# A change to a kernel

A Trainium2 kernel in Tile for eight cores. Each change is traced through the code before it is run; then its result is given, and at the end why.

## The inputs

From the reference program:

~~~python
kernel_name = 'mk_prb_d1_jaxref_r4_aa847f'
_drawn_inputs = setup_float32
def setup_float32(seed: int=0):
    np.random.seed(seed)
    _w = jnp.asarray
    def _L0_attn_setup():
        import jax, jax.numpy as jnp
        import numpy as np
        import math
        THETA = 500.0
        SCALE = 1.0
        NUM_HEADS = 16
        def apply_rope(t, theta=THETA, scale=SCALE):
            D = t.shape[-1]
            L = t.shape[-2]
            half = D // 2
            freqs = 1.0 / theta ** (jnp.arange(half, dtype=jnp.float32) / half)
            angles = scale * jnp.arange(L, dtype=jnp.float32)[:, None] * freqs[None, :]
            cos = jnp.cos(angles)
            sin = jnp.sin(angles)
            t1, t2 = (t[..., :half], t[..., half:])
            return jnp.concatenate([t1 * cos - t2 * sin, t1 * sin + t2 * cos], axis=-1)
        key = jax.random.key(0)
        k1, k2, k3 = jax.random.split(key, 3)
        B, L, Dm = (2, 1024, 256)
        x = jax.random.normal(k1, (B, L, Dm), dtype=jnp.float32)
        w_qkv = jax.random.normal(k2, (Dm, 3 * Dm), dtype=jnp.float32) * (1.0 / math.sqrt(Dm))
        b_qkv = jnp.zeros((3 * Dm,), dtype=jnp.float32)
        w_out = jax.random.normal(k3, (Dm, Dm), dtype=jnp.float32) * (1.0 / math.sqrt(Dm))
        b_out = jnp.zeros((Dm,), dtype=jnp.float32)
        return {'x': x, 'w_qkv': w_qkv, 'b_qkv': b_qkv, 'w_out': w_out, 'b_out': b_out}
    _L0_attn_in = _L0_attn_setup()
    def _L0_ffn_setup():
        import jax, jax.numpy as jnp
        import numpy as np
        B, S, D, T = (4, 1024, 256, 8)
        key = jax.random.key(0)
        k1, k2, k3, k4 = jax.random.split(key, 4)
        x = jax.random.normal(k1, (B, S, D), dtype=jnp.float32)
        tile_sigs = jax.random.normal(k2, (T, D), dtype=jnp.float32)
        bound = 1.0 / np.sqrt(D)
        W = jax.random.uniform(k3, (T, D, D), minval=-bound, maxval=bound, dtype=jnp.float32)
        b = jax.random.uniform(k4, (T, D), minval=-bound, maxval=bound, dtype=jnp.float32)
        return {'x': x, 'tile_sigs': tile_sigs, 'W': W, 'b': b}
    _L0_ffn_in = _L0_ffn_setup()
    _d = {'L0_attn_x': _L0_attn_in['x'], 'L0_attn_w_qkv': _L0_attn_in['w_qkv'], 'L0_attn_b_qkv': _L0_attn_in['b_qkv'], 'L0_attn_w_out': _L0_attn_in['w_out'], 'L0_attn_b_out': _L0_attn_in['b_out'], 'L0_ffn_tile_sigs': _L0_ffn_in['tile_sigs'], 'L0_ffn_W': _L0_ffn_in['W'], 'L0_ffn_b': _L0_ffn_in['b']}
    _x0 = _d['L0_attn_x']
    _d['L0_attn_x'] = jax.random.normal(jax.random.fold_in(jax.random.key(0), 1), (2, 2048, 256), dtype=_x0.dtype)
    del _x0
    return _d
def setup_float32(seed=0):
    import zlib
    import numpy as np
    out = dict(_drawn_inputs(seed))
    spreads = {'L0_attn_b_qkv': (0.0, 0.1), 'L0_attn_b_out': (0.0, 0.1)}
    factors = {}
    for name, (base, spread) in spreads.items():
        noise = np.random.default_rng([zlib.crc32(name.encode()), seed]).standard_normal(out[name].shape)
        drawn = base * np.exp(spread * noise) if base else spread * noise
        out[name] = jnp.asarray(drawn.astype(out[name].dtype))
    for name, factor in factors.items():
        out[name] = (out[name] * factor).astype(out[name].dtype)
    return out
def setup_inputs():
    return {k: jnp.asarray(v).astype(jnp.bfloat16) for k, v in setup_float32(0).items()}
~~~

## The kernel

This version passes the check below.

~~~python
import numpy as np
import ml_dtypes
from contextlib import ExitStack
import concourse.bass as bass
import concourse.tile as tile
from concourse import mybir
from concourse.replica_groups import get_cc_xor_peer_info
dt = mybir.dt
A = mybir.AluOpType
AF = mybir.ActivationFunctionType
BF = dt.bfloat16
F32 = dt.float32
PSUM = bass.MemoryType.PSUM
ET = mybir.EngineType
L = 2048
D = 256
H = 16
NCH = 4
QB = 256
NQB = 2
def input_shard_spec():
    return {"L0_attn_x": ("core_a", None, None)}
def _rope_table():
    half = 8
    freqs = (1.0 / np.float32(500.0) ** (np.arange(half, dtype=np.float32) / np.float32(half))).astype(np.float32)
    ang = (np.arange(L, dtype=np.float32)[:, None] * freqs[None, :]).astype(np.float32)
    cos, sin = np.cos(ang), np.sin(ang)
    i = np.arange(128) % 8
    blk = (np.arange(128) % 32) // 8
    tab = np.empty((NCH, 128, 512), np.float32)
    for g in range(NCH):
        tok = np.concatenate([g * 512 + 4 * np.arange(128) + j for j in range(4)])
        c, s = cos[tok].T[i], sin[tok].T[i]
        b = blk[:, None]
        tab[g] = np.where(b < 2, c, np.where(b == 2, s, -s))
    return tab.astype(ml_dtypes.bfloat16)
def _rope_sum():
    m = np.zeros((128, 128), np.float32)
    for s in range(4):
        for i in range(8):
            for ob, ibs in ((0, (0, 3)), (1, (1, 2)), (2, (1, 2)), (3, (0, 3))):
                for ib in ibs:
                    m[32 * s + 8 * ib + i, 32 * s + 8 * ob + i] = 1.0
    return m.astype(ml_dtypes.bfloat16)
def kernel(tc, ins, outs):
    nc = tc.nc
    x = ins["L0_attn_x"][0]
    wqkv = ins["L0_attn_w_qkv"]
    bqkv = ins["L0_attn_b_qkv"]
    wout = ins["L0_attn_w_out"]
    bout = ins["L0_attn_b_out"]
    sigs = ins["L0_ffn_tile_sigs"]
    W = ins["L0_ffn_W"]
    fb = ins["L0_ffn_b"]
    out = outs[0]
    tk_d = nc.inline_tensor(_rope_table(), name="ropetab")
    cm = np.zeros((128, 256), np.float32)
    cm[:, 0:128] = np.eye(128)
    cm = cm.astype(ml_dtypes.bfloat16)
    cm[:, 128:256] = _rope_sum()
    cm_d = nc.inline_tensor(cm, name="cmats")
    iota_d = nc.inline_tensor(np.tile(np.arange(8, dtype=np.float32), (128, 1)), name="iota8")
    with ExitStack() as es:
        cp = es.enter_context(tc.tile_pool(name="const", bufs=1))
        wk = es.enter_context(tc.tile_pool(name="work", bufs=2))
        pp = es.enter_context(tc.tile_pool(name="pbuf", bufs=4))
        ps = es.enter_context(tc.tile_pool(name="ps", bufs=2, space=PSUM))
        pa = es.enter_context(tc.tile_pool(name="pa", bufs=2, space=PSUM))
        pacc = es.enter_context(tc.tile_pool(name="pacc", bufs=1, space=PSUM))
        def aux(shape=(128, 512), dtype=F32):
            return pa.tile(list(shape), dtype, name="aux", tag="aux")
        pid = nc.sync.partition_id()
        xs = [cp.tile([128, 4, D], BF, name=f"xs{g}") for g in range(NCH)]
        tk = [cp.tile([128, 512], BF, name=f"tk{g}") for g in range(NCH)]
        chunk = [(pid + g) % 4 for g in range(NCH)]
        def load_x(g):
            nc.sync.dma_start(out=xs[g][:], in_=x[bass.ds(chunk[g] * 512, 512), :].rearrange("(p j) d -> p j d", j=4))
        def load_tk(g):
            nc.sync.dma_start(out=tk[g][:], in_=tk_d[bass.ds(chunk[g], 1), :, :][0])
        cmt = cp.tile([128, 256], BF, name="cmt")
        ident = cmt[:, 0:128]
        rsum = cmt[:, 128:256]
        wq_s = cp.tile([128, 2, 768], BF, name="wq_s")
        bq1 = cp.tile([1, 768], BF, name="bq1")
        load_x(0)
        nc.scalar.dma_start(out=wq_s[:], in_=wqkv[:, :].rearrange("(c p) n -> p c n", p=128))
        nc.scalar.dma_start(out=cmt[:], in_=cm_d[:, :])
        load_tk(0)
        nc.sync.dma_start(out=bq1[:], in_=bqkv[:].unsqueeze(0))
        ones = cp.tile([128, 128], BF, name="ones_s")
        nc.vector.memset(ones[:], 1.0)
        mhalf = cp.tile([128, 4], F32, name="mhalf")
        nc.gpsimd.memset(mhalf[:], -0.5)
        for g in range(1, NCH):
            load_x(g)
            load_tk(g)
        sg_s = cp.tile([8, D], BF, name="sg_s")
        nc.sync.dma_start(out=sg_s[:], in_=sigs[:, :])
        iota = cp.tile([128, 8], F32, name="iota_s")
        nc.sync.dma_start(out=iota[:], in_=iota_d[:, :])
        wo = cp.tile([128, 2, D], BF, name="wo")
        nc.sync.dma_start(out=wo[:], in_=wout[:, :].rearrange("(c p) n -> p c n", p=128))
        w2 = cp.tile([128, 2, 8, D], BF, name="w2")
        for c in range(2):
            nc.sync.dma_start(out=w2[:, c], in_=W[:, c * 128:(c + 1) * 128, :].rearrange("t p e -> p t e"))
        fb_s = cp.tile([128, 8 * D], BF, name="fb_s")
        bo_s = cp.tile([128, D], BF, name="bo_s")
        bo1 = cp.tile([1, D], BF, name="bo1")
        vt = [cp.tile([128, 4, H, 32], BF, name=f"vt{g}") for g in range(NCH)]
        kT = [cp.tile([128, 4, 512], BF, name=f"kT{g}") for g in range(NCH)]
        qT = [cp.tile([128, 512], BF, name=f"qT{c}") for c in range(4)]
        xnT = [cp.tile([128, 2, 512], BF, name=f"xnT{g}") for g in range(NCH)]
        mv0 = cp.tile([128, 4, 2], F32, name="mv0")
        bcol = cp.tile([128, 8], F32, name="bcol")
        wE = cp.tile([128, 2, 2, H, 2, 16], BF, name="wE")
        bE = cp.tile([1, 2, H, 2, 16], BF, name="bE")
        def dup_view(t, off):
            return t[:, off:off + 256].rearrange("p (h i) -> p h i", h=H).unsqueeze(2).to_broadcast([t.shape[0], H, 2, 16])
        for dc in range(2):
            nc.vector.tensor_copy(wE[:, dc, 1], dup_view(wq_s[:, dc], 256))
            nc.scalar.copy(wE[:, dc, 0], dup_view(wq_s[:, dc], 0))
        for w in range(2):
            nc.gpsimd.tensor_copy(bE[:, w], dup_view(bq1, 256 * w))
        wEf = wE[:].rearrange("p c w h a i -> p c w (h a i)")
        bEf = bE[:].rearrange("p w h a i -> p w (h a i)")
        def ln(g, fast):
            st = wk.tile([128, 4, 6], F32, name="st")
            mv = mv0 if g == 0 else wk.tile([128, 4, 2], F32, name="mv")
            for j in range(4):
                nc.vector.bn_stats(st[:, j], xs[g][:, j])
            for j in range(4):
                nc.vector.bn_aggr(mv[:, j], st[:, j])
            ve = wk.tile([128, 4], F32, name="ve")
            nc.gpsimd.tensor_scalar(ve[:], mv[:, :, 1], 1.0, 1e-5, A.mult, A.add)
            rstd = wk.tile([128, 4], F32, name="rstd")
            nc.gpsimd.tensor_tensor(rstd[:], ve[:], mhalf[:], A.pow)
            xn = wk.tile([128, 4, D], BF, name="xn")
            if fast:
                for j in range(4):
                    nc.vector.tensor_scalar(xn[:, j], xs[g][:, j], mv[:, j, 0:1], rstd[:, j:j + 1], A.subtract, A.mult)
            else:
                nm = wk.tile([128, 4], F32, name="nm")
                nc.gpsimd.tensor_tensor(nm[:], mv[:, :, 0], rstd[:], A.mult)
                nc.gpsimd.tensor_scalar(nm[:], nm[:], -1.0, 0.0, A.mult, A.add)
                for j in range(4):
                    nc.gpsimd.tensor_scalar(xn[:, j], xs[g][:, j], rstd[:, j:j + 1], nm[:, j:j + 1], A.mult, A.add)
            return xn
        def transp(dst, src):
            tp = aux((128, 2, 4, 128), BF)
            for c in range(2):
                for j in range(4):
                    nc.tensor.transpose(tp[:, c, j], src[:, j, c * 128:(c + 1) * 128], ident)
            nc.vector.tensor_copy(dst[:].rearrange("p c t -> p (c t)"), tp[:].rearrange("p c j t -> p (c j t)"))
        def proj_k(g, c):
            kp = aux()
            for dc in range(2):
                nc.tensor.matmul(kp[:], wEf[:, dc, 1, 128 * c:128 * (c + 1)], xnT[g][:, dc], start=dc == 0, stop=dc == 1)
            nc.vector.scalar_tensor_tensor(kT[g][:, c], kp[:], bcol[:, 4 + c:5 + c], tk[g][:], A.add, A.mult)
        def proj_q(c):
            qp = aux()
            for dc in range(2):
                nc.tensor.matmul(qp[:], wEf[:, dc, 0, 128 * c:128 * (c + 1)], xnT[0][:, dc], start=dc == 0, stop=dc == 1)
            qu = wk.tile([128, 512], BF, name="qu")
            nc.vector.scalar_tensor_tensor(qu[:], qp[:], bcol[:, c:c + 1], tk[0][:], A.add, A.mult)
            q2 = aux()
            nc.tensor.matmul(q2[:], rsum, qu[:], start=True, stop=True)
            if c < 2:
                nc.scalar.copy(qT[c][:], q2[:])
            else:
                nc.vector.tensor_copy(qT[c][:], q2[:])
        def proj_v(g, jp):
            vp = aux((128, 2, 256))
            for jj in range(2):
                j = 2 * jp + jj
                for dc in range(2):
                    nc.tensor.matmul(vp[:, jj], xnT[g][:, dc, j * 128:(j + 1) * 128], wq_s[:, dc, 512:768], start=dc == 0, stop=dc == 1)
            nc.vector.tensor_copy(vt[g][:, 2 * jp:2 * jp + 2, :, 0:16], vp[:].rearrange("p j (h i) -> p j h i", h=H))
        def vones(g):
            nc.gpsimd.memset(vt[g][:, :, :, 16:32], 1.0)
        def bias_cols():
            bp = aux((128, 8))
            for w in range(2):
                for c in range(4):
                    nc.tensor.matmul(bp[:, 4 * w + c:4 * w + c + 1], bEf[:, w, 128 * c:128 * (c + 1)], ones[0:1, 0:1], start=True, stop=True)
            nc.vector.tensor_copy(bcol[:], bp[:])
        base = cp.tile([128, 4, D], F32, name="base")
        oh = cp.tile([128, 4, 8], F32, name="oh")
        sT = cp.tile([128, 2, 8], BF, name="sT")
        xT = cp.tile([128, 2, 512], BF, name="xT")
        nmean = cp.tile([128, 4], F32, name="nmean")
        ssum = cp.tile([128, 8], F32, name="ssum")
        def ffn_sign():
            nc.gpsimd.memset(fb_s[:], 0.0)
            nc.gpsimd.memset(bo_s[:], 0.0)
            nc.sync.dma_start(out=fb_s[0:1, :], in_=fb[:, :].flatten().unsqueeze(0))
            nc.sync.dma_start(out=bo1[:], in_=bout[:].unsqueeze(0))
            sgn = wk.tile([8, D], BF, name="sgn")
            sgl = wk.tile([8, D], BF, name="sgl")
            nc.vector.tensor_scalar(sgn[:], sg_s[:], 0.0, None, A.is_gt)
            nc.vector.tensor_scalar(sgl[:], sg_s[:], 0.0, None, A.is_lt)
            nc.vector.tensor_tensor(sgn[:], sgn[:], sgl[:], A.subtract)
            sp = aux((128, 2, 8), BF)
            for c in range(2):
                nc.tensor.transpose(sp[:, c], sgn[:, c * 128:(c + 1) * 128], ident[0:8, 0:8])
            nc.vector.tensor_copy(sT[:], sp[:])
        def ffn_route():
            rp = aux((128, 5, 8))
            for c in range(2):
                nc.tensor.matmul(rp[:, 4], ones[:], sT[:, c], start=c == 0, stop=c == 1)
            for j in range(4):
                for c in range(2):
                    nc.tensor.matmul(rp[:, j], xT[:, c, j * 128:(j + 1) * 128], sT[:, c], start=c == 0, stop=c == 1)
            nc.vector.tensor_copy(ssum[:], rp[:, 4])
            nc.vector.tensor_scalar(nmean[:], mv0[:, :, 0], -1.0, None, A.mult)
            for j in range(4):
                sc = wk.tile([128, 8], F32, name="sc")
                nc.vector.scalar_tensor_tensor(sc[:], ssum[:], nmean[:, j:j + 1], rp[:, j], A.mult, A.add)
                m8 = wk.tile([128, 8], F32, name="m8")
                i8 = wk.tile([128, 8], dt.uint32, name="i8")
                nc.vector.max_with_indices(m8[:], i8[:], sc[:])
                fi = wk.tile([128, 1], F32, name="fi")
                nc.vector.tensor_copy(fi[:], i8[:, 0:1])
                nc.vector.tensor_scalar(oh[:, j], iota[:], fi[:], None, A.is_equal)
        def ffn_part(j, q):
            yp = aux((128, 2, 256))
            t0 = 2 * q
            for dc in range(2):
                nc.tensor.matmul(yp[:], xnT[0][:, dc, j * 128:(j + 1) * 128], w2[:, dc, t0:t0 + 2], start=dc == 0, stop=False)
            nc.tensor.matmul(yp[:], ones[:], fb_s[:, t0 * 256:(t0 + 2) * 256], start=False, stop=True)
            for u in range(2):
                t = t0 + u
                prev = xs[0][:, j] if t == 0 else base[:, j]
                nc.vector.scalar_tensor_tensor(base[:, j], yp[:, u], oh[:, j, t:t + 1], prev, A.mult, A.add)
        def out_bias():
            bvp = aux((128, 2))
            for c in range(2):
                nc.tensor.matmul(bvp[:, c:c + 1], bq1[:, 512 + 128 * c:640 + 128 * c], ones[0:1, 0:1], start=True, stop=True)
            bvc = wk.tile([128, 2], BF, name="bvc")
            nc.vector.tensor_copy(bvc[:], bvp[:])
            bop = aux((1, 256))
            for c in range(2):
                nc.tensor.matmul(bop[:], bvc[:, c:c + 1], wo[:, c], start=c == 0, stop=c == 1)
            nc.vector.tensor_tensor(bo_s[0:1, :], bop[:], bo1[:], A.add)
        def attn_unit(b, g, c, jp, sp):
            sc = ps.tile([128, 1024], F32, name="slot", tag="slot")
            for t in range(2):
                for u in range(2):
                    s = 2 * sp + u
                    j = 2 * jp + t
                    nc.tensor.matmul(
                        sc[:, u * 512 + t * 256:u * 512 + (t + 1) * 256],
                        kT[g][32 * s:32 * s + 32, c, j * 128:(j + 1) * 128],
                        qT[c][32 * s:32 * s + 32, b * QB:(b + 1) * QB],
                        start=True, stop=True, tile_position=(32 * s, 0))
            p = pp.tile([128, 1024], BF, name="pexp")
            nc.scalar.activation(p[:], sc[:], AF.Exp, scale=0.25)
            return p
        def attn_pv(acc, p, b, g, c, jp, sp):
            for t in range(2):
                for u in range(2):
                    s = 2 * sp + u
                    j = 2 * jp + t
                    nc.tensor.matmul(
                        acc[32 * s:32 * s + 32, c * 256:(c + 1) * 256],
                        vt[g][:, j, 4 * c + s],
                        p[:, u * 512 + t * 256:u * 512 + (t + 1) * 256],
                        start=(g == 0 and jp == 0 and t == 0 and c % 2 == 0),
                        stop=(g == NCH - 1 and jp == 1 and t == 1),
                        tile_position=(0, 32 * s), skip_group_check=True)
        oN = {}
        def norm_c(acc, b, c):
            aS = wk.tile([128, 256], BF, name="aS")
            nc.vector.tensor_copy(aS[:], acc[:, c * 256:(c + 1) * 256])
            tp = aux((128, 2, 128), BF)
            for h in range(2):
                nc.tensor.transpose(tp[:, h], aS[:, h * 128:(h + 1) * 128], ident)
            tv = tp[:].rearrange("p h (s e) -> p h s e", s=4)
            rl = wk.tile([128, 2, 4], F32, name="rl")
            nc.vector.reciprocal(rl[:], tv[:, :, :, 16])
            if c == 0:
                oN[b] = wk.tile([128, 2, 4, 4, 16], BF, name="oN")
            nc.vector.tensor_tensor(oN[b][:, :, c], tv[:, :, :, 0:16], rl[:].unsqueeze(3).to_broadcast([128, 2, 4, 16]), A.mult)
        oT = {}
        def back_t(b, cc):
            tp = aux((128, 2, 128), BF)
            for h in range(2):
                nc.tensor.transpose(tp[:, h], oN[b][:, h, 2 * cc:2 * cc + 2].rearrange("p c s i -> p (c s i)"), ident)
            if cc == 0:
                oT[b] = wk.tile([128, 2, 2, 128], BF, name="oT")
            nc.vector.tensor_copy(oT[b][:, cc], tp[:])
        res = [cp.tile([128, 2, D], BF, name=f"res{b}") for b in range(NQB)]
        recv = [cp.tile([128, 8, 2 * D], BF, name=f"recv{b}") for b in range(NQB)]
        ov = out.rearrange("b l d -> (b l) d").rearrange("(r p j) d -> p r j d", r=8, j=4)
        def out_proj(b):
            op = aux((128, 2, 256))
            for t in range(2):
                for cc in range(2):
                    nc.tensor.matmul(op[:, t], oT[b][:, cc, t], wo[:, cc], start=cc == 0, stop=False)
                nc.tensor.matmul(op[:, t], ones[:], bo_s[:], start=False, stop=True)
                nc.vector.tensor_tensor(res[b][:, t], op[:, t], base[:, 2 * b + t], A.add)
        def send(b):
            with tc.collective(replica_groups=[list(range(8))], shared_outs=[recv[b][:]], sems=1, stream=f"s{b}") as cc:
                for arm in tc.SwitchCoreId([ET.Pool, ET.SP]):
                    rank = arm.logical % 8
                    node = arm.node_id_4
                    if rank:
                        peer = get_cc_xor_peer_info(arm.logical, rank, node_id_4=node)
                        cc.remote_dma(recv[b][:, rank], res[b][:].rearrange("p t d -> p (t d)"), remote_sem=cc.sems[0],
                                      pid=peer.peer_pid, routing_id=peer.peer_routing_id, dma_engine_mask=peer.peer_dma_mask)
                    else:
                        cc.wait_entry_barrier(synchronizes=[])
                        nc.sync.dma_start(out=ov[:, 0, 2 * b:2 * b + 2, :], in_=res[b][:])
                        tot = 0
                        for r in range(1, 8):
                            tot += bin(get_cc_xor_peer_info(arm.logical + r, r, node_id_4=node).peer_dma_mask).count("1")
                        cc.wait_inc(cc.sems[0], tot, acquire=[recv[b][:]])
                        nc.sync.dma_start(out=ov[:, 1:8, 2 * b:2 * b + 2, :],
                                          in_=recv[b][:, 1:8].rearrange("p r (t d) -> p r t d", t=2))
        xn0 = ln(0, True)
        transp(xnT[0], xn0)
        bias_cols()
        proj_k(0, 0)
        proj_q(0)
        vones(0)
        steps = []
        def chunk_steps(g):
            box = {}
            steps.append(lambda: box.update(xn=ln(g, False)))
            steps.append(lambda: vones(g))
            steps.append(lambda: transp(xnT[g], box["xn"]))
            for c in range(4):
                steps.append(lambda c=c: proj_k(g, c))
                if c % 2:
                    steps.append(lambda c=c: proj_v(g, c // 2))
        units = [(b, g, c, jp, sp) for b in range(NQB) for g in range(NCH) for c in range(4) for jp in range(2) for sp in range(2)]
        pend = []
        acc = {}
        def retire(item):
            p, uu = item
            b, g, c, jp, sp = uu
            if b not in acc:
                acc[b] = pacc.tile([128, 1024], F32, name="acc")
            attn_pv(acc[b], p, *uu)
            if g == NCH - 1 and jp == 1 and sp == 1:
                norm_c(acc[b], b, c)
                if c % 2:
                    back_t(b, c // 2)
                if c == 3:
                    out_proj(b)
                    send(b)
        for n, uu in enumerate(units):
            b, g, c, jp, sp = uu
            if b == 0 and g == 0 and jp == 0 and sp == 0:
                if c == 0:
                    proj_v(0, 0)
                    proj_v(0, 1)
                    for cn in range(1, 4):
                        steps.append(lambda c=cn: proj_k(0, c))
                        steps.append(lambda c=cn: proj_q(c))
                    chunk_steps(1)
            if b == 0 and g < 3 and g > 0 and c == 0 and jp == 0 and sp == 0:
                chunk_steps(g + 1)
            if b == 0 and g == 3 and c == 0 and jp == 0 and sp == 0:
                steps.append(ffn_sign)
                steps.append(lambda: transp(xT, xs[0]))
                steps.append(out_bias)
                steps.append(ffn_route)
                for j in range(4):
                    for q in range(4):
                        steps.append(lambda j=j, q=q: ffn_part(j, q))
            p = attn_unit(*uu)
            pend.append((p, uu))
            if len(pend) > 2:
                retire(pend.pop(0))
            if steps:
                steps.pop(0)()
            last_of_chunk = b == 0 and g < 3 and c == 3 and jp == 1 and sp == 1
            last_of_c = b == 0 and g == 0 and jp == 1 and sp == 1
            if last_of_chunk:
                while steps:
                    steps.pop(0)()
        while pend:
            retire(pend.pop(0))
~~~

## The check

Each version is built for the chip and then run in the instruction-level simulator with its race detector on. The run must end, and the outputs must be finite and agree with the reference within bounds. A version can fail by a data race, a semaphore race, a deadlock, NaN or inf, wrong values, a read of memory that it has not written, or a refusal by the build. The simulator fills memory that was never written with NaN and refuses most reads of bytes that still belong to an earlier tile. Tile gives a tile its slot at its first write; tiles of one tag take their slots in the order in which the code first writes them, while other ready work may be reordered; a deadlock over slots is found when the kernel is built.

## Change 1, to the kernel above

~~~diff
--- before.py
+++ after.py
@@ -63,7 +63,7 @@
     with ExitStack() as es:
         cp = es.enter_context(tc.tile_pool(name="const", bufs=1))
         wk = es.enter_context(tc.tile_pool(name="work", bufs=2))
-        pp = es.enter_context(tc.tile_pool(name="pbuf", bufs=4))
+        pp = es.enter_context(tc.tile_pool(name="pbuf", bufs=7))
         ps = es.enter_context(tc.tile_pool(name="ps", bufs=2, space=PSUM))
         pa = es.enter_context(tc.tile_pool(name="pa", bufs=2, space=PSUM))
         pacc = es.enter_context(tc.tile_pool(name="pacc", bufs=1, space=PSUM))
@@ -103,8 +103,9 @@
         w2 = cp.tile([128, 2, 8, D], BF, name="w2")
         for c in range(2):
             nc.sync.dma_start(out=w2[:, c], in_=W[:, c * 128:(c + 1) * 128, :].rearrange("t p e -> p t e"))
-        fb_s = cp.tile([128, 8 * D], BF, name="fb_s")
-        bo_s = cp.tile([128, D], BF, name="bo_s")
+        fb9 = cp.tile([128, D], BF, name="fb9")
+        ohx = cp.tile([128, 4, 128], BF, name="ohx")
+        ohT = cp.tile([128, 4, 128], BF, name="ohT")
         bo1 = cp.tile([1, D], BF, name="bo1")
         vt = [cp.tile([128, 4, H, 32], BF, name=f"vt{g}") for g in range(NCH)]
         kT = [cp.tile([128, 4, 512], BF, name=f"kT{g}") for g in range(NCH)]
@@ -190,9 +191,10 @@
         nmean = cp.tile([128, 4], F32, name="nmean")
         ssum = cp.tile([128, 8], F32, name="ssum")
         def ffn_sign():
-            nc.gpsimd.memset(fb_s[:], 0.0)
-            nc.gpsimd.memset(bo_s[:], 0.0)
-            nc.sync.dma_start(out=fb_s[0:1, :], in_=fb[:, :].flatten().unsqueeze(0))
+            nc.gpsimd.memset(fb9[:], 0.0)
+            nc.gpsimd.memset(ohx[:], 0.0)
+            nc.gpsimd.memset(ohx[:, :, 0:1], 1.0)
+            nc.sync.dma_start(out=fb9[1:9, :], in_=fb[:, :])
             nc.sync.dma_start(out=bo1[:], in_=bout[:].unsqueeze(0))
             sgn = wk.tile([8, D], BF, name="sgn")
             sgl = wk.tile([8, D], BF, name="sgl")
@@ -221,12 +223,17 @@
                 fi = wk.tile([128, 1], F32, name="fi")
                 nc.vector.tensor_copy(fi[:], i8[:, 0:1])
                 nc.vector.tensor_scalar(oh[:, j], iota[:], fi[:], None, A.is_equal)
+                nc.vector.tensor_scalar(ohx[:, j, 1:9], iota[:], fi[:], None, A.is_equal)
+        def ffn_oht():
+            op = aux((128, 4, 128), BF)
+            for j in range(4):
+                nc.tensor.transpose(op[:, j], ohx[:, j], ident)
+            nc.vector.tensor_copy(ohT[:], op[:])
         def ffn_part(j, q):
             yp = aux((128, 2, 256))
             t0 = 2 * q
             for dc in range(2):
-                nc.tensor.matmul(yp[:], xnT[0][:, dc, j * 128:(j + 1) * 128], w2[:, dc, t0:t0 + 2], start=dc == 0, stop=False)
-            nc.tensor.matmul(yp[:], ones[:], fb_s[:, t0 * 256:(t0 + 2) * 256], start=False, stop=True)
+                nc.tensor.matmul(yp[:], xnT[0][:, dc, j * 128:(j + 1) * 128], w2[:, dc, t0:t0 + 2], start=dc == 0, stop=dc == 1)
             for u in range(2):
                 t = t0 + u
                 prev = xs[0][:, j] if t == 0 else base[:, j]
@@ -240,7 +247,7 @@
             bop = aux((1, 256))
             for c in range(2):
                 nc.tensor.matmul(bop[:], bvc[:, c:c + 1], wo[:, c], start=c == 0, stop=c == 1)
-            nc.vector.tensor_tensor(bo_s[0:1, :], bop[:], bo1[:], A.add)
+            nc.vector.tensor_tensor(fb9[0:1, :], bop[:], bo1[:], A.add)
         def attn_unit(b, g, c, jp, sp):
             sc = ps.tile([128, 1024], F32, name="slot", tag="slot")
             for t in range(2):
@@ -255,15 +262,15 @@
             p = pp.tile([128, 1024], BF, name="pexp")
             nc.scalar.activation(p[:], sc[:], AF.Exp, scale=0.25)
             return p
-        def attn_pv(acc, p, b, g, c, jp, sp):
+        def attn_pv(acc, p2, b, g, c, jp):
             for t in range(2):
-                for u in range(2):
-                    s = 2 * sp + u
-                    j = 2 * jp + t
+                j = 2 * jp + t
+                for s in range(4):
+                    u = s % 2
                     nc.tensor.matmul(
                         acc[32 * s:32 * s + 32, c * 256:(c + 1) * 256],
                         vt[g][:, j, 4 * c + s],
-                        p[:, u * 512 + t * 256:u * 512 + (t + 1) * 256],
+                        p2[s // 2][:, u * 512 + t * 256:u * 512 + (t + 1) * 256],
                         start=(g == 0 and jp == 0 and t == 0 and c % 2 == 0),
                         stop=(g == NCH - 1 and jp == 1 and t == 1),
                         tile_position=(0, 32 * s), skip_group_check=True)
@@ -296,7 +303,7 @@
             for t in range(2):
                 for cc in range(2):
                     nc.tensor.matmul(op[:, t], oT[b][:, cc, t], wo[:, cc], start=cc == 0, stop=False)
-                nc.tensor.matmul(op[:, t], ones[:], bo_s[:], start=False, stop=True)
+                nc.tensor.matmul(op[:, t], ohT[:, 2 * b + t], fb9[:], start=False, stop=True)
                 nc.vector.tensor_tensor(res[b][:, t], op[:, t], base[:, 2 * b + t], A.add)
         def send(b):
             with tc.collective(replica_groups=[list(range(8))], shared_outs=[recv[b][:]], sems=1, stream=f"s{b}") as cc:
@@ -316,6 +323,7 @@
                         cc.wait_inc(cc.sems[0], tot, acquire=[recv[b][:]])
                         nc.sync.dma_start(out=ov[:, 1:8, 2 * b:2 * b + 2, :],
                                           in_=recv[b][:, 1:8].rearrange("p r (t d) -> p r t d", t=2))
+        es.enter_context(tc.manual_schedule(engines={ET.PE}))
         xn0 = ln(0, True)
         transp(xnT[0], xn0)
         bias_cols()
@@ -325,59 +333,72 @@
         steps = []
         def chunk_steps(g):
             box = {}
-            steps.append(lambda: box.update(xn=ln(g, False)))
-            steps.append(lambda: vones(g))
-            steps.append(lambda: transp(xnT[g], box["xn"]))
+            steps.append(lambda: (box.update(xn=ln(g, False)), vones(g), transp(xnT[g], box["xn"])))
             for c in range(4):
                 steps.append(lambda c=c: proj_k(g, c))
                 if c % 2:
                     steps.append(lambda c=c: proj_v(g, c // 2))
-        units = [(b, g, c, jp, sp) for b in range(NQB) for g in range(NCH) for c in range(4) for jp in range(2) for sp in range(2)]
+        doubles = [(b, g, c, jp) for b in range(NQB) for g in range(NCH) for c in range(4) for jp in range(2)]
         pend = []
         acc = {}
         def retire(item):
-            p, uu = item
-            b, g, c, jp, sp = uu
+            p2, dd = item
+            b, g, c, jp = dd
             if b not in acc:
                 acc[b] = pacc.tile([128, 1024], F32, name="acc")
-            attn_pv(acc[b], p, *uu)
-            if g == NCH - 1 and jp == 1 and sp == 1:
-                norm_c(acc[b], b, c)
-                if c % 2:
-                    back_t(b, c // 2)
-                if c == 3:
-                    out_proj(b)
-                    send(b)
-        for n, uu in enumerate(units):
-            b, g, c, jp, sp = uu
-            if b == 0 and g == 0 and jp == 0 and sp == 0:
-                if c == 0:
-                    proj_v(0, 0)
-                    proj_v(0, 1)
+            attn_pv(acc[b], p2, *dd)
+            if g == NCH - 1 and jp == 1:
+                def fin(b=b, c=c):
+                    norm_c(acc[b], b, c)
+                    if c % 2:
+                        back_t(b, c // 2)
+                    if c == 3:
+                        if b == 0:
+                            steps.append(lambda: (out_proj(0), send(0)))
+                        else:
+                            out_proj(b)
+                            send(b)
+                return fin
+            return None
+        for n, dd in enumerate(doubles):
+            b, g, c, jp = dd
+            if b == 0 and c == 0 and jp == 0:
+                if g == 0:
+                    steps.append(lambda: proj_v(0, 0))
                     for cn in range(1, 4):
                         steps.append(lambda c=cn: proj_k(0, c))
                         steps.append(lambda c=cn: proj_q(c))
-                    chunk_steps(1)
-            if b == 0 and g < 3 and g > 0 and c == 0 and jp == 0 and sp == 0:
-                chunk_steps(g + 1)
-            if b == 0 and g == 3 and c == 0 and jp == 0 and sp == 0:
-                steps.append(ffn_sign)
-                steps.append(lambda: transp(xT, xs[0]))
-                steps.append(out_bias)
-                steps.append(ffn_route)
-                for j in range(4):
-                    for q in range(4):
-                        steps.append(lambda j=j, q=q: ffn_part(j, q))
-            p = attn_unit(*uu)
-            pend.append((p, uu))
-            if len(pend) > 2:
-                retire(pend.pop(0))
-            if steps:
-                steps.pop(0)()
-            last_of_chunk = b == 0 and g < 3 and c == 3 and jp == 1 and sp == 1
-            last_of_c = b == 0 and g == 0 and jp == 1 and sp == 1
-            if last_of_chunk:
-                while steps:
+                        if cn == 1:
+                            steps.append(lambda: proj_v(0, 1))
+                if g < 3:
+                    chunk_steps(g + 1)
+                else:
+                    steps.append(ffn_sign)
+                    steps.append(lambda: transp(xT, xs[0]))
+                    steps.append(out_bias)
+                    steps.append(ffn_route)
+                    steps.append(ffn_oht)
+                    for j in range(4):
+                        for q in range(4):
+                            steps.append(lambda j=j, q=q: ffn_part(j, q))
+            p0 = attn_unit(b, g, c, jp, 0)
+            fin = None
+            if len(pend) > 1:
+                fin = retire(pend.pop(0))
+            p1 = attn_unit(b, g, c, jp, 1)
+            pend.append(((p0, p1), dd))
+            if fin:
+                fin()
+            npop = 1
+            if b == 0 and g < 3:
+                left = 8 - (2 * c + jp)
+                npop = -(-len(steps) // left)
+            if b == 0 and g == 0:
+                npop = max(npop, 2)
+            for _ in range(npop):
+                if steps:
                     steps.pop(0)()
         while pend:
-            retire(pend.pop(0))
+            fin = retire(pend.pop(0))
+            if fin:
+                fin()
~~~

### Trace

1. Hunks in order.
- `pp` goes from `bufs=4` to `bufs=7`.
- `fb_s` and `bo_s` go. `fb9` [128,256], `ohx` and `ohT` [128,4,128] come, all bf16 in `cp`.
- `ffn_sign` zeroes `fb9` and `ohx`, sets `ohx` column 0 to 1.0, and loads rows 1 to 8 of `fb9`.
- `ffn_route` writes a second one-hot into `ohx[:, j, 1:9]`. `ffn_oht` transposes it through an `aux` bank.
- `ffn_part` loses its bias matmul; `out_bias` writes `fb9[0:1]`; `out_proj` multiplies `ohT[:, 2 * b + t]` by `fb9`.
- `attn_pv` handles four heads from a pair of `pexp` tiles.
- `tc.manual_schedule(engines={ET.PE})` is entered before the body.
- The main loop runs 64 doubles with a new step queue, and `retire` returns a deferred `fin`.

2. Space. Seven `pexp` tiles of 2048 bytes add 6144 per partition. `fb_s` and `bo_s` gave 4096 + 512; `fb9`, `ohx`, `ohT` take 512 + 1024 + 1024. Net growth is about 4 KiB. The large constants (`xs` 8, `vt` 16, `kT` 16, `recv` 16, `w2` 8, `xnT` 8 KiB and so on) come to a little over 100 KiB against about 208 usable. PSUM is unchanged: `slot` 2 × 2 banks, `aux` 2 banks, `acc` 2 banks, eight in all.

3. Is the moved bias the same arithmetic? Before, `yp` carried `fb[t]` and `oh` picked one t. Now `base` is xs plus the selected product. Column j of `ohT` has a 1 at row 0 and a 1 at row 1 + idx, so `ohT.T @ fb9` gives `fb9[0] + fb9[1+idx]`, which is bout plus the routed bias. The token block is `2 * b + t`, the same one as `base[:, 2 * b + t]`. The values agree.

4. Are all 128 rows entering that matmul written? `nc.gpsimd.memset(fb9[:], 0.0)` covers every row, then `fb9[1:9, :]` takes `fb` of shape [8,256], and row 0 takes `bop + bo1`, one PSUM and one SBUF input, on VectorE. `ohx` is zeroed in full, so columns 9 to 127 are zeros and not NaN. The overlapping writes come from Pool, a DMA queue and VectorE in traced order; Tile creates those dependencies. The VectorE writes start at partition 0, or cover all partitions.

5. Operand rules for `ffn_oht`. The transpose takes a bf16 [128,128] input and writes a bf16 `aux` view of 4 × 128 × 2 = 1024 bytes, inside one bank, with contiguous even runs, the form where the Trainium skill's PSUM page says every element lands at its own address. It does not accumulate, so four transposes in one bank are harmless. `ohT` is copied by VectorE, since GpSimd has no path to PSUM.

6. Does a consumer get traced before its producer? At n=0 the queue holds proj_v(0,0), k1, q1, proj_v(0,1), k2, q2, k3, q3, plus seven steps of chunk 1: fifteen. `left` is 8, so `npop` is 2.
- n=0: v(0,0), k1. n=1: q1, v(0,1). n=2: k2, q2. n=3: k3, q3.
- n=2 is c=1 and needs `kT[0][:, 1]` and `qT[1]`; both exist. It retires (0,0,0,0), which reads `vt[0]` j 0 and 1, written at n=0, with `vones(0)` ahead of the loop.
- n=3 retires jp=1, reading j 2 and 3, written at n=1.
- n=4, c=2, has k2 and q2; n=6, c=3, has k3 and q3.
- n=4 to 7 leave 7, 5, 3, 1 steps before popping 2, 2, 2, 1. The queue is empty at the end of n=7.

7. Middle chunks. n=8 queues seven steps with `left` 8, so one pop per trip; n=14 takes the last, and n=16 begins g=2 with `kT[2]` complete. `vt[2]` is first read at n=18. Chunk 3 follows at n=16 to 22. The removed drain on `last_of_chunk` is thus covered by the quota `-(-len(steps) // left)`.

8. Last chunk. n=24 queues five setup steps and sixteen `ffn_part`, 21 in all, one per trip: n=24 to 44. Item 31, (0,3,3,1), retires at n=33 and its `fin` appends `out_proj(0), send(0)` behind the rest; it runs at n=45, after `base`, `ohT` and `fb9` are complete. Is anything stranded in `steps`? The final trip is n=63, so no. Items 62 and 63 retire after the loop, and item 63's `fin` calls `out_proj(1)` and `send(1)` directly.

9. Order within the FFN setup: `ffn_sign` zeroes `fb9`, `out_bias` writes row 0, `ffn_route` fills `ohx`, `ffn_oht` reads it. The order `transp(xT, xs[0])` before `ffn_route` also holds.

10. Accumulation flags. For c=0, jp=0, t=0, the four s write quadrants 0 to 3, each with start, clearing its own bank × quadrant. t=1 adds. c=1 has no start and finds columns 256 to 511 clear, so it overwrites. c=2 starts bank 1. PE keeps the traced order, and matmuls complete in program order. The four neighbours are column tiles with the full 128 rows, not different row tiles, so the two-row-tile collision does not apply. `attn_unit` still puts its two row tiles in different banks by `u * 512`.

11. Indexing: the old p for `sp` held s = 2·sp + u; now `p2[s // 2]` with `u = s % 2`. The same columns.

12. Can a fixed PE order wait on itself?
- `pexp`: tile 2n reuses the slot of tile 2n−7, in double n−4, whose reads were traced at n−2. At most five tiles are live before the retire.
- `slot`: a unit waits for the exp of the unit two back, which needs only earlier matmuls and a free `pexp`.
- `acc`: `acc[1]` is first written at n=34; the last reader of `acc[0]`, `norm_c` for c=3, is in `fin` at n=33. Its `aS` copy waits only on earlier transposes.
- `aux`: `proj_q` needs `qp` then `q2`, with `qu` from VectorE between; two slots suffice.
- `transp` inside the merged chunk step waits for `ln` on VectorE and Pool, which waits on PE work only for the `xn` slot, released by earlier transposes.
No edge points to a later PE instruction.

13. Deferred `fin`: is `acc` bank 0 overwritten while `norm_c` for c=0 reads it? The read is traced at n=27, the c=1 `attn_pv` at n=28. Tile's bank tracking orders two engines on one bank of one tensor.

14. `send(0)` now comes at n=45. Its arms run on Pool and SP; no later `ln` or memset needs Pool, so a wait for peers holds up no compute on Pool. The body of `tc.manual_schedule` is not printed; the verdict rests on its name and arguments.

15. Weighing: no fault was met. The riskiest new access is the 128-row `ohT` by `fb9` matmul, closed by the two full memsets and by `steps.append(ffn_oht)` standing ahead of `out_proj`. A remaining doubt is a deadlock from the manual PE order, which the slot counts argue against. A pass is forecast.

Verdict before the run: it passes the check (chance of passing: 87 in 100).

### Result

The version passed the check.

## Why change 1 passed

A near version read memory that it had not written, or went out of bounds:

~~~text
concourse.bass_interp.WorkerFailure: Worker process crashed during simulation: 1 (exit code 1), 2 (exit code 1), 3 (exit code 1), 4 (exit code 1), 5 (exit code 1), 6 (exit code 1), 7 (exit code 1), 8 (exit code 1)
Worker 1 raised RuntimeError: Attempt to read data for sbuf tensor base_179 (id: 47) accessed memory that's uninitialized
(The other workers' errors are in this exception's `raised`, and on stderr.)
~~~

From that version to this one:

~~~diff
--- before.py
+++ after.py
@@ -354,6 +354,9 @@
                         back_t(b, c // 2)
                     if c == 3:
-                        out_proj(b)
-                        send(b)
+                        if b == 0:
+                            steps.append(lambda: (out_proj(0), send(0)))
+                        else:
+                            out_proj(b)
+                            send(b)
                 return fin
             return None
~~~

The easiest place to break was `out_proj` for b=0. It adds `base[:, 2 * b + t]`, token blocks 0 and 1, and `base` is written only by `ffn_part`, which is spread over the step queue one per trip.

Double 31, (0,3,3,1), retires at n=33. The queue built at n=24 holds five setup steps and sixteen `ffn_part` calls. By the time `fin()` runs at n=33, nine steps have gone, so only the four calls for j=0 are done. `base[:, 1]` gets its first write when that same trip pops a step, after `fin()`.

The near version called `out_proj(b)` inside `fin`, so the read of `base[:, 1]` stood before any write in the code, with no earlier write for Tile to order it behind. The message fits: "sbuf tensor base_179" accessed memory "that's uninitialized". The message does not name the reading instruction. Only `ffn_part`, which for t > 0 reads what the step for the previous t wrote, and `out_proj` read `base`, so the code leaves `out_proj(0)`'s add with t=1.

`steps.append(lambda: (out_proj(0), send(0)))` puts the pair behind the twelve steps still queued, so it runs at n=45, after the last `ffn_part` at n=44. For b=1 the direct call comes after the loop. The rule comes from the code and the message: a consumer must stand after all of its producer's writes whose results it needs in traced order, and one that stands ahead of its tile's first write of those bytes reads memory never written, or bytes that still belong to an earlier tile.

On a chip. No chip run of this version is shown, and a pass in the simulator leaves that open.

The trace in hindsight. The forecast was right. Step 8 decided it: 21 steps over n=24 to 44, item 31 retiring at n=33, the pair at n=45; all recount correctly.

Step 3 is false in "which is bout plus the routed bias": row 0 of `fb9` is `bop` + `bo1`, so it also carries the V bias projected through `wo`, as step 4's `bop + bo1` implies. The equivalence still holds, since `bo_s` held the same sum.

Step 15 named the `ohT` by `fb9` matmul as riskiest; the near version failed on `base`, which step 8 had closed. Step 14 rested on the unprinted body of `tc.manual_schedule`. The pass settles, for the simulator, step 15's doubt of a deadlock from the manual PE order. Step 12's "waits only on earlier transposes" leaves out the `attn_pv` matmuls whose sums the `aS` copy reads; they too stand earlier on PE, so its conclusion holds.

To carry over. When work is spread over a queue popped once per trip, count the trip at which each consumer is traced against the trip of its producer's last step, and check that a deferred consumer is queued behind those steps.
